# A change to a kernel

A Trainium2 kernel in raw Bass. Each change is traced through the code before it is run; then its result is given, and at the end why.

## The inputs

The reference program's inputs, by name, type and shape:

~~~text
r_item_emb_d128: float32 [2048, 128]
r_item_id: int32 [2048]
r_likes_level: int32 [2048]
r_views_level: int32 [2048]
r_item_seq: int32 [2048, 50]
L0_rec_item_table: float32 [91718, 128]
L0_rec_cate_table: float32 [11, 128]
L0_rec_mm_w: float32 [128, 128]
L0_rec_mm_b: float32 [128]
L0_rec_mm_ln_g: float32 [128]
L0_rec_mm_ln_b: float32 [128]
L0_rec_aw1: float32 [512, 64]
L0_rec_ab1: float32 [64]
L0_rec_aw2: float32 [64, 1]
L0_rec_ab2: float32 [1]
L0_rec_se_w1: float32 [5, 2]
L0_rec_se_b1: float32 [2]
L0_rec_se_w2: float32 [2, 5]
L0_rec_se_b2: float32 [5]
L0_rec_bil_W: float32 [4, 128, 128]
L0_rec_cross_K: float32 [2, 1920, 1920]
L0_rec_cross_bias: float32 [2, 1920]
L0_rec_w1: float32 [1920, 512]
L0_rec_b1: float32 [512]
L0_rec_ln1g: float32 [512]
L0_rec_ln1b: float32 [512]
L0_rec_w2: float32 [512, 256]
L0_rec_b2: float32 [256]
L0_rec_ln2g: float32 [256]
L0_rec_ln2b: float32 [256]
L0_rec_w3: float32 [256, 1]
L0_rec_b3: float32 [1]
~~~

## The kernel

This version passes the check below. Parts that the changes do not touch are left out, as marked.

~~~python
from contextlib import ExitStack
import concourse.bass as bass
from concourse import mybir
ALU = mybir.AluOpType
ACT = mybir.ActivationFunctionType
AX = mybir.AxisListType
F32 = mybir.dt.float32
F32R = mybir.dt.float32r
I32 = mybir.dt.int32
P = 128
EMB = 128
SEQ = 50
# ... lines 13 to 19 stand in the diff
NB = TPC * P
GRP = 10
SUB = 5
NG = SEQ // GRP
KG = 5
UNITS = FEATS // KG
# ... lines 26 to 32 stand in the diff
H2 = 256
RING = 4
WRING = 6
LOOK = RING - 1
FINAL = 9
SBUFS = 3
BANKS = 3
# ... lines 40 to 42 left out
DMA = 16
ROWS = {}
_at = 0
for _name, _n in (("mm_b", EMB), ("mm_g", EMB), ("mm_lb", EMB), ("ab1", HID), ("aw2", HID), ("b1", H1),
                  ("b2", H2), ("se_w1", 2 * FIELDS), ("se_b1", 2), ("se_w2", 2 * FIELDS), ("se_b2", FIELDS),
# ... lines 48 to 54 left out
for _name, _n in (("g1", 4), ("lb1", 4), ("g2", 2), ("lb2", 2), ("w3", 2 * TPC * TPC), ("cb", 2 * FEATS), ("ab1t", 1), ("aw2h", 2)):
# ... lines 56 to 58 left out
BLOCKS = 2 * FEATS * UNITS
STREAM = BLOCKS + FEATS
STEPS = 2 * FEATS
# ... lines 62 to 69 left out
        self.layer, self.n = (None, None) if chunk is None else divmod(k, FEATS)
# ... lines 71 to 75 left out
def make_plan():
# ... lines 77 to 84 left out
    for c in range(1, CHUNKS):
        at = open_steps + STEPS * (c - 1)
# ... lines 87 to 91 left out
        s, last = ks[0], ks[-1]
# ... lines 93 to 107 left out
def build(nc, idx_d, table_d, cate_d, embT_d, rows_d, cols_d, mmw_d, aw1_d, bil_d, kx_d, w1_d, w2_d, out_d, ntiles):
    assert sum(TILES) == ntiles
    with ExitStack() as ctx:
# ... lines 111 to 114 left out
        def sem(name):
            return ctx.enter_context(nc.semaphore(name))
        dnn_d = nc.dram_tensor("dnn_scratch", (ntiles, P, FEATS, P), F32, kind="Internal").ap()
        img_d = nc.dram_tensor("img_scratch", (ntiles, P, EMB), F32, kind="Internal").ap()
        xps = ps("xps", [P, BANKS + 1, 512])
        FCB = BANKS
        mps = xps[:, FCB, :]
# ... lines 122 to 128 left out
        tps2 = spare[:, 0:SUB * P]
# ... lines 130 to 132 left out
        x1f = sb("x1f", [P, TPC, FEATS, P])
        x0f = sb("x0f", [P, TPC, FEATS, P])
        assert nc.sbuf_base == x_at + 8 * TPC * FEATS * P
        X1l = nc.alloc_sbuf_tensor_at("X1l", [P, TPC, FEATS, P], F32R, offset=x_at)
        X0l = nc.alloc_sbuf_tensor_at("X0l", [P, TPC, FEATS, P], F32R, offset=x_at + 4 * TPC * FEATS * P)
        X0h = sb("X0h", [P, TPC, FEATS, P], F32R)
        X1h = sb("X1h", [P, TPC, FEATS, P], F32R)
        raw_at = -(-nc.sbuf_base // 32) * 32
        raw = sb("raw", [P, WRING, KG * P])
# ... lines 142 to 161 left out
        cb = tiny[:, 0:2]
# ... lines 163 to 181 left out
        dn = sb("dn", [P, TPC * H1 // P, P])
# ... lines 183 to 198 left out
        bil = sb("bil", [P, 4, EMB])
# ... lines 200 to 209 left out
        def col(name, k, n=1):
            a, _ = COLS[name]
            return cols[:, a + k:a + k + n]
# ... lines 213 to 229 left out
        raw_landed = [sem(f"raw_landed{i}") for i in range(WRING)]
        w_free = sem("w_free")
        x1_free = sem("x1_free")
        rows_landed = [sem(f"rows_landed{i}") for i in range(2)]
        split_free = sem("split_free")
        hi_done = sem("hi_done")
# ... lines 236 to 239 left out
        x_ready = sem("x_ready")
        x0_free = sem("x0_free")
        bank_free = sem("bank_free")
        mm_done = sem("mm_done")
# ... lines 244 to 250 stand in the diff
        S_free = sem("S_free")
        tp_ready = sem("tp_ready")
        tp_free = sem("tp_free")
# ... lines 254 to 264 left out
        scaled = sem("scaled")
# ... lines 266 to 279 left out
        dn_full = sem("dn_full")
# ... lines 281 to 291 left out
        TOTAL = CHUNKS * STREAM
# ... lines 293 to 296 left out
        ENDING = TOTAL - FINAL
# ... lines 298 to 302 left out
        def raw_slot(w):
            return w % WRING
# ... lines 305 to 308 left out
        def by_tile(x, c):
            return x.rearrange("p (t b) -> p t b", b=P)[:, 0:TILES[c], :]
# ... lines 311 to 321 left out
        def _(sp):
            sp.dma_start(idx_all[:, 0, :], idx_d[:, 0, :]).then_inc(idx_first, DMA)
            sp.dma_start(idx_all[:, 1:ntiles, :], idx_d[:, 1:ntiles, :]).then_inc(idx_in, DMA)
            sp.dma_start(dn[:].rearrange("p f b -> p (f b)"), embT_d).then_inc(img_in, DMA)
            sp.dma_start(mmw, mmw_d).then_inc(img_in, DMA)
            sp.dma_start(img_rows.rearrange("p q n -> p (q n)"), rows_d[:, 0:IMG_ROWS]).then_inc(img_in, DMA)
            sp.dma_start(rows[:], rows_d[:, IMG_ROWS:NROWS]).then_inc(consts_in, DMA)
            sp.dma_start(cols[:], cols_d).then_inc(consts_in, DMA)
            sp.dma_start(aw1, aw1_d.rearrange("(q p) n -> p q n", p=P)).then_inc(consts_in, DMA)
            sp.dma_start(bil[:], bil_d.rearrange("i d e -> d i e")).then_inc(late_in, DMA)
            sp.dma_start(w2[:], w2_d.rearrange("(k p) n -> p k n", p=P)).then_inc(late_in, DMA)
# ... lines 333 to 335 left out
            for w in range(ENDING):
                if w == TOTAL - STREAM + 2 * WRING:
                    sp.wait_ge(e_done, 1)
                    for f in range(ENDING, TOTAL):
                        sp.dma_start(final_slot(raw_final, f), source(f)).then_inc(final_landed, DMA)
                if w >= WRING:
                    sp.wait_ge(w_free, 1).then_inc(w_free, -1)
                src = source(w)
                sp.dma_start(raw[:, raw_slot(w), 0:width(w)], src).then_inc(raw_landed[raw_slot(w)], DMA)
            sp.wait_ge(out_stored, CHUNKS * DMA)
        @block.gpsimd
        def _(pool):
# ... lines 348 to 351 left out
            pool.wait_ge(idx_first, DMA)
            def gather(dst, table, t, s, landed):
# ... lines 354 to 356 left out
                ).then_inc(landed, DMA)
# ... lines 358 to 364 left out
            for t in range(ntiles):
                for g, (first, n) in enumerate(groups(t)):
                    if g == 2 and t + 1 < ntiles and t != LAST:
                        if t == 0:
                            pool.wait_ge(idx_in, DMA)
# ... lines 370 to 375 left out
                    for s in range(2 * n):
                        gather(e[:, first + s, :], table_d, t, first + s, there)
                        if t >= AHEAD and (s + 1) % SUB == 0:
                            pool.wait_ge(there, count - (GRP - s - 1) * DMA)
# ... lines 380 to 384 left out
        def _(pe):
            mm = nc.tensor.matmul
            def images():
                pe.wait_ge(img_in, 3 * DMA)
# ... lines 389 to 410 left out
            def hidden(shared=True, n=SUB):
                pe.wait_ge(te_ready, 1).then_inc(te_ready, -1)
                for a, b in ((0, 512), (512, SUB * P)) if n == SUB else ((0, n * P),):
                    if a and shared:
                        pe.wait_ge(hscore_free, 1).then_inc(hscore_free, -1)
                    for u in range(2):
                        last = mm(hsum[u * HID:(u + 1) * HID, a:b], A12[:], eT[:, u, a:b], start=True, stop=False)
                    if b == n * P:
                        last.then_inc(eT_free, 2)
                    for u in range(2):
                        last = mm(hsum[u * HID:(u + 1) * HID, a:b], A3[:], teT[:, u, a:b], start=False, stop=True)
                last.then_inc(h_ready, 1)
            def score(to=hscore, n=SUB):
                pe.wait_ge(hid_ready, 1).then_inc(hid_ready, -1)
                for s in range(n):
                    last = mm(to[:, 2 * s:2 * s + 2], hidT[:, s * P:(s + 1) * P], col("aw2h", 0, 2), start=True, stop=True)
                last.then_inc(score_ready, 1)
            def head_share(t):
# ... lines 429 to 431 left out
                mm(mps[:, P:2 * P], A02[:], tT[:, par, :], start=True, stop=True)
                mm(mps[:, 2 * P:2 * P + 1], tT[:, par, :], avec[:], start=True, stop=True).then_inc(m_ready, 1)
            def tail_turn2(t):
                pe.wait_ge(se_ready, 1).then_inc(se_ready, -1)
                pe.wait_ge(tp2_free, 1).then_inc(tp2_free, -1)
                for f in range(FIELDS):
                    last = nc.tensor.transpose(tps2[:, f * P:(f + 1) * P], S[:, t % SBUFS, f, :], ident[:])
                last.then_inc(tp2_ready, 1)
            def tail_turn(t):
                pe.wait_ge(se_ready, 1).then_inc(se_ready, -1)
                pe.wait_ge(tp_free, 1).then_inc(tp_free, -1)
# ... lines 443 to 455 stand in the diff
                if kg == 0:
                    pe.wait_ge(bank_free, 1).then_inc(bank_free, -1)
                w = c * STREAM + (layer * FEATS + n) * UNITS + kg
                low = raw_slot(w)
                pe.wait_ge(w_ready, 1).then_inc(w_ready, -1)
                for i in range(KG):
                    k = kg * KG + i
                    if n == 0:
                        pe.wait_ge(x_ready, 1).then_inc(x_ready, -1)
                    wh, wl = Wh[:, split_slot(w), i * P:(i + 1) * P], Wl[:, low, i * P:(i + 1) * P]
                    m0 = mm(out, wh, Xh[:, 0:T, k, :], start=(k == 0), stop=False)
                    m1 = mm(out, wh, Xl[:, 0:T, k, :], start=False, stop=False)
                    m2 = mm(out, wl, Xh[:, 0:T, k, :], start=False, stop=(k == FEATS - 1))
                    if i == 0:
                        m0.then_inc(split_free, 1)
                        if c and layer == 0 and n == 0 and kg == 0:
                            m1.then_inc(x0_free, 1)
                        if w:
                            m2.then_inc(w_free, 1)
                if kg == UNITS - 1:
                    m2.then_inc(mm_done, 1)
            def final_products(b):
                T = TILES[-1]
                for f in range(FINAL):
                    k = FEATS - FINAL + f
                    if b == 0:
                        pe.wait_ge(final_ready, 1).then_inc(final_ready, -1)
                        pe.wait_ge(x_ready, 1).then_inc(x_ready, -1)
                    w = ENDING + f
                    out, xh, xl = xps[:, b, :], X0h[:, b, k, :], X0l[:, b, k, :]
                    mm(out, xh, final_slot(hi_final, w), start=False, stop=False)
                    mm(out, xh, final_slot(lo_final, w), start=False, stop=False)
                    last = mm(out, xl, final_slot(hi_final, w), start=False, stop=(k == FEATS - 1))
                    if k == FEATS - 1:
                        last.then_inc(mm_done, 1)
                    if f == 0 and b > 1:
                        fc_w2(b - 2, b - 2)
# ... lines 493 to 498 stand in the diff
                whole = FEATS - FINAL if c == CHUNKS - 1 else FEATS
                for k, b in [(k, b) for k in range(whole) for b in tiles]:
                    if b == 0:
                        pe.wait_ge(w_ready, 1).then_inc(w_ready, -1)
                        pe.wait_ge(x_ready, 1).then_inc(x_ready, -1)
                    if k == 0 and b < BANKS:
                        pe.wait_ge(bank_free, 1).then_inc(bank_free, -1)
                    elif k == 0:
                        pe.wait_ge(bank4_free, 1).then_inc(bank4_free, -1)
                    w = c * STREAM + BLOCKS + k
                    s, low = split_slot(w), raw_slot(w)
                    out = xps[:, b, :]
                    xh, xl = X0h[:, b, k, :], X0l[:, b, k, :]
                    m0 = mm(out, xh, Wh[:, s, 0:H1], start=(k == 0), stop=False)
                    m1 = mm(out, xh, Wl[:, low, 0:H1], start=False, stop=False)
                    m2 = mm(out, xl, Wh[:, s, 0:H1], start=False, stop=(k == FEATS - 1))
                    if b == 0:
                        m0.then_inc(split_free, 1)
                        if c + 1 < CHUNKS and k:
                            m1.then_inc(x0_free, 1)
                    if b == 1:
                        m0.then_inc(w_free, 1)
                    if k == FEATS - 1 and b == 0:
                        m2.then_inc(mm_done, 1)
                if c + 1 < CHUNKS:
                    m2.then_inc(mm_done, 1)
                for b in range(T, BANKS):
                    pe.wait_ge(bank_free, 1).then_inc(bank_free, -1)
# ... lines 527 to 533 left out
            def fc_w2(j, bank=FCB):
# ... lines 535 to 537 left out
                for k in range(H1 // P):
                    last = mm(xps[:, bank, 0:H2], h1_T(j)[:, k, :], w2[:, k, :], start=(k == 0), stop=(k == H1 // P - 1))
                last.then_inc(fmm_ready, 1)
            def fc_turn2(js, bank=FCB):
# ... lines 542 to 544 left out
                for k in range(H2 // P):
                    for i, j in enumerate(js):
                        at = (len(js) * k + i) * P
                        last = nc.tensor.transpose(xps[:, bank, at:at + P], h2(j)[:, k * P:(k + 1) * P], ident[:])
                last.then_inc(fT_ready, 1)
            def fc_w3(T):
                pe.wait_ge(bank4_free, 1).then_inc(bank4_free, -1)
                for js in pairs(T):
                    pe.wait_ge(g_ready, 1).then_inc(g_ready, -1)
                    for j in js:
                        for k in range(H2 // P):
                            last = mm(mps[0:T, 0:P], col("w3", (k * TPC + j) * TPC, T), g2T([j], k)[:, 0, :],
                                      start=(j == 0 and k == 0), stop=(j == T - 1 and k == H2 // P - 1))
                last.then_inc(logits_ready, 1)
            def opening_step(p):
                if p.summed:
                    pe.wait_ge(hscore_free, 1).then_inc(hscore_free, -1)
                    score(hscore2, groups(p.summed[0])[p.summed[1]][1])
# ... lines 563 to 569 stand in the diff
                    transposes(*p.grp, 0)
                    transposes2(*p.grp, p.swing is not None)
                elif p.swing is not None:
                    head_turn()
                if p.share is not None:
                    head_share(p.share)
            def step(p):
                T, k = p.fc, p.k
                products(p.chunk, p.layer, p.n, 0)
                if T and 2 <= k < T + 2:
                    fc_turn1(k - 2)
# ... lines 581 to 587 stand in the diff
                if p.grp:
                    transposes(*p.grp, 1)
                elif p.swing is not None:
# ... lines 591 to 597 left out
                products(p.chunk, p.layer, p.n, 2)
                if T and 2 <= k < T + 2:
                    fc_w2(k - 2)
                if p.share is not None:
# ... lines 602 to 604 left out
                if p.lift is not None:
                    tail_turn(p.lift)
# ... lines 607 to 609 left out
            for p in opening:
                if p.lift == 0:
                    pe.wait_ge(late_in, 2 * DMA)
# ... lines 613 to 630 left out
        def _(act):
            af = nc.scalar.activation
            def done(ins):
                link(act, act_done, ins)
            def images():
                act.wait_ge(img_var, 1).then_inc(img_var, -1)
                af(img_sd, img_mv[:, :, 1], ACT.Sqrt, bias=eps[:]).then_inc(img_sd_ready, 1)
                act.wait_ge(img_norm, 1).then_inc(img_norm, -1)
                flat = dn[:].rearrange("p t n -> p (t n)")
                af(flat, flat, ACT.Gelu).then_inc(img_gelu, 1)
                act.wait_ge(img_gelu, 1).then_inc(img_gelu, -1)
                act.dma_start(img_d.rearrange("t p n -> p t n"), dn[:]).then_inc(img_stored, DMA)
                act.wait_ge(img_stored, DMA)
            def head_fetch(t):
                b = t % SBUFS
                act.dma_start(S[:, b, 3, :], img_d[t]).then_inc(img_landed[b], DMA)
# ... lines 647 to 652 left out
            def copy_eT2(swing, n):
                act.wait_ge(tp2_ready, 1).then_inc(tp2_ready, -1)
                act.wait_ge(eT_free, 1).then_inc(eT_free, -1)
                if swing is not None:
                    af(tT[:, swing % 2, :], gps2, ACT.Copy).then_inc(tT_ready, 1)
                done(af(eT[:, 1, 0:n * P], tps2[:, 0:n * P], ACT.Copy))
                act.sem_inc(tp2_free, 1)
                act.sem_inc(eT_ready, 1)
            def copy_tT(t):
                act.wait_ge(tp_ready, 1).then_inc(tp_ready, -1)
                done(af(tT[:, t % 2, :], gps, ACT.Copy))
                act.sem_inc(tp_free, 1)
                act.sem_inc(tT_ready, 1)
            def exps(t, g):
                first, n = groups(t)[g]
                act.wait_ge(sc_ready, 1).then_inc(sc_ready, -1)
                if g:
                    af(corr[:, g:g + 1], nmax[:, g - 1:g], ACT.Exp, scale=-1.0, bias=nmax[:, g:g + 1])
                done(af(pw[:, g % 2, 0:2 * n], sc[:, first:first + 2 * n], ACT.Exp, bias=nmax[:, g:g + 1], accum_out=gsum[:, g:g + 1]))
                act.sem_inc(p_ready, 1)
            def weigh(t, g):
                first, n = groups(t)[g]
                for s in range(2 * n):
                    x = e[:, first + s, :]
                    last = af(x, x, ACT.Copy, scale=pw[:, g % 2, s:s + 1])
                last.then_inc(weighed, 1)
            def tail_gate():
# ... lines 680 to 692 stand in the diff
                    done(af(dn[:, 0:FIELDS, :].rearrange("p s b -> p (s b)"), tps, ACT.Copy))
                    act.sem_inc(tp_free, 1)
                act.sem_inc(S_free, 1)
                act.sem_inc(seT_ready, 1)
# ... lines 697 to 712 stand in the diff
                if w == ENDING:
                    act.wait_ge(final_landed, FINAL * DMA)
                af(final_slot(hi_final, w), final_slot(raw_final, w), ACT.Copy).then_inc(hi_done, 1)
            def rows_load(c):
                act.wait_ge(x1_free, 1).then_inc(x1_free, -1)
                act.wait_ge(dnn_stored, DMA * (BASE[c] + TILES[c] - TILES[0]))
                for i, (a, b) in enumerate(LOADS):
                    act.dma_start(x1f[:, 0:TILES[c], a:b, :],
                                  dnn_d[BASE[c]:BASE[c] + TILES[c], :, a:b, :].rearrange("t p f b -> p t f b")).then_inc(rows_landed[i], DMA)
            def r_hi(c, k):
                for i, (a, _) in enumerate(LOADS):
                    if k == a:
                        act.wait_ge(rows_landed[i], c * DMA)
                act.wait_ge(x0_free, 1).then_inc(x0_free, -1)
                T = TILES[c]
                af(X0h[:, 0:T, k, :], x1f[:, 0:T, k, :], ACT.Copy).then_inc(hi_done, 1)
            def x_hi(c, layer, n):
                act.wait_ge(xnew_ready, 1).then_inc(xnew_ready, -1)
                Xh = X1h if layer == 0 else X0h
                af(Xh[:, 0:TILES[c], n, :], fresh(c, layer, n), ACT.Copy).then_inc(xhi_done, 1)
            def fc_sd(T):
                act.wait_ge(fvar_ready, 1).then_inc(fvar_ready, -1)
                af(fsd[:, 0:T], fmv[:, 0:T, 1], ACT.Sqrt, bias=eps[:]).then_inc(fsd_ready, 1)
            def fc_sd1(j):
                act.wait_ge(fvar_ready, 1).then_inc(fvar_ready, -1)
                af(fsd[:, j:j + 1], fmv[:, j, 1:2], ACT.Sqrt, bias=eps[:]).then_inc(fsd_ready, 1)
            def fc_gelu1(j, bank=FCB):
                act.wait_ge(fT_ready, 1).then_inc(fT_ready, -1)
                for k in range(H1 // P):
                    last = af(h1_T(j)[:, k, :], xps[:, bank, k * P:(k + 1) * P], ACT.Gelu, scale=col("g1", k), bias=col("lb1", k))
# ... lines 743 to 746 left out
            def fc_gelu2(js, bank=FCB):
                act.wait_ge(fT_ready, 1).then_inc(fT_ready, -1)
                n = len(js)
                for k in range(H2 // P):
                    last = af(g2T(js, k), xps[:, bank, n * k * P:n * (k + 1) * P].rearrange("p (t b) -> p t b", t=n),
                              ACT.Gelu, scale=col("g2", k), bias=col("lb2", k))
# ... lines 753 to 756 left out
            def fc_exp(c):
                T = TILES[c]
                act.wait_ge(logits_ready, 1).then_inc(logits_ready, -1)
                if c:
                    act.wait_ge(out_stored, c * DMA)
                done(af(probs[0:T, :], mps[0:T, 0:P], ACT.Exp, scale=-1.0, bias=neg_b3[0:T, :]))
                act.sem_inc(bank4_free, 1)
                act.sem_inc(lexp_ready, 1)
            def fc_out(c):
                act.wait_ge(probs_ready, 1).then_inc(probs_ready, -1)
                act.dma_start(out_d[BASE[c]:BASE[c] + TILES[c], :], probs[0:TILES[c], :]).then_inc(out_stored, DMA)
# ... lines 768 to 782 stand in the diff
                    copy_eT2(p.swing, n)
                elif p.swing is not None:
                    copy_tT(p.swing)
                if p.summed:
                    exps(*p.summed)
# ... lines 788 to 795 stand in the diff
                    r_hi(c, FEATS - 1)
                if T and k == T + 6:
# ... lines 798 to 800 left out
                if p.pair is not None:
                    tail_copy(p.pair)
                unit(c, 3 * k)
                if p.fetch is not None:
                    head_fetch(p.fetch)
# ... lines 806 to 812 stand in the diff
                if p.gate is not None:
                    tail_gate()
# ... lines 815 to 819 left out
                elif p.swing is not None:
# ... lines 821 to 826 left out
                if p.pair is not None:
                    tail_store(p.pair)
                if T and k in (1, T + 2):
                    fc_sd(T)
# ... lines 831 to 837 stand in the diff
                            final_hi(f)
                    else:
# ... lines 840 to 846 left out
            act.sem_inc(eT_free, 2)
            act.wait_ge(consts_ok, 1).then_inc(consts_ok, -1)
# ... lines 849 to 857 stand in the diff
                w1_stage(c)
            T = TILES[-1]
# ... lines 860 to 879 left out
        def _(dve):
            v = nc.vector
            def done(ins):
                link(dve, dve_done, ins)
            def images():
# ... lines 885 to 902 left out
                v.tensor_tensor(dn[:], dn[:], wide(2), ALU.add).then_inc(img_norm, 1)
            def head_aim(t):
                par, b = t % 2, t % SBUFS
                dve.wait_ge(img_landed[b], (t // SBUFS + 1) * DMA)
                dve.wait_ge(feat_landed[b], (t // SBUFS + 1) * (3 * DMA))
# ... lines 908 to 924 left out
            def times_target(t, n=SUB):
                par = t % 2
                dve.wait_ge(eT_ready, 2).then_inc(eT_ready, -2)
                if n == SUB:
                    v.tensor_tensor(teT[:].rearrange("p u (s b) -> p (u s) b", b=P), eT[:].rearrange("p u (s b) -> p (u s) b", b=P),
                                    tT[:, par:par + 1, :].to_broadcast([P, GRP, P]), ALU.mult).then_inc(te_ready, 1)
# ... lines 931 to 941 left out
            def softmax_max(t, g, scores=hscore):
# ... lines 943 to 952 left out
                v.tensor_scalar(nmax[:, g:g + 1], gmax[:], -1.0, before, ALU.mult, ALU.min).then_inc(sc_ready, 1)
# ... lines 954 to 962 left out
            def history(t, g):
# ... lines 964 to 968 left out
                done(v.tensor_reduce(hist[:] if g else acc[:, par, :], x, AX.X, ALU.add))
                dve.sem_inc(e_free, 1)
                if g:
                    done(v.scalar_tensor_tensor(out=acc[:, par, :], in0=acc[:, par, :], scalar=corr[:, g:g + 1],
                                                in1=hist[:], op0=ALU.mult, op1=ALU.add))
            def tail_fold(t):
                b = t % SBUFS
                done(v.tensor_scalar(S[:, b, 4, :], acc[:, t % 2, :], rinv[:], None, ALU.mult))
                done(v.tensor_reduce(z5[:, FIELDS - 1:FIELDS], S[:, b, FIELDS - 1, :], AX.X, ALU.add))
                last_w1 = row("se_w1").rearrange("p (j f) -> p j f", j=2)[:, :, FIELDS - 1]
                done(v.scalar_tensor_tensor(out=se2[:], in0=last_w1, scalar=z5[:, FIELDS - 1:FIELDS], in1=separt[:, t % 2, :],
                                            op0=ALU.mult, op1=ALU.add))
                w2v = row("se_w2").rearrange("p (f j) -> p f j", j=2)
                done(v.scalar_tensor_tensor(out=se10[:].rearrange("p (f j) -> p f j", j=2),
                                            in0=se2[:].rearrange("p (o j) -> p o j", o=1).to_broadcast([P, FIELDS, 2]),
                                            scalar=0.0, in1=w2v, op0=ALU.max, op1=ALU.mult))
                done(v.tensor_reduce(g5[:], se10[:].rearrange("p (f j) -> p f j", j=2), AX.X, ALU.add))
                done(v.tensor_tensor(g5[:], g5[:], row("se_b2"), ALU.add))
                dve.sem_inc(gate_ready, 1)
            def tail_gate_apply(t):
                b = t % SBUFS
                dve.wait_ge(gexp_ready, 1).then_inc(gexp_ready, -1)
                done(v.tensor_scalar(g5[:], g5[:], 1.0, None, ALU.add))
                done(v.reciprocal(g5[:], g5[:]))
# ... lines 993 to 1022 stand in the diff
                v.tensor_tensor(Wl[:, rs, 0:n], raw[:, rs, 0:n], Wh[:, slot, 0:n].bitcast(F32),
                                ALU.subtract).then_inc(lo_done, 1)
            def final_lo(w):
                dve.wait_ge(hi_done, 1).then_inc(hi_done, -1)
                v.tensor_tensor(final_slot(lo_final, w), final_slot(raw_final, w), final_slot(hi_final, w).bitcast(F32),
                                ALU.subtract).then_inc(final_ready, 1)
            def w_out():
                dve.wait_ge(lo_done, 1).then_inc(lo_done, -1)
                dve.sem_inc(w_ready, 1)
            def r_lo(c, k):
                T = TILES[c]
# ... lines 1034 to 1049 stand in the diff
                if layer == 1:
                    done(v.tensor_tensor(xn, xn, X1h[:, 0:T, n, :].bitcast(F32), ALU.add))
                    done(v.tensor_tensor(xn, xn, X1l[:, 0:T, n, :].bitcast(F32), ALU.add))
                dve.sem_inc(xnew_ready, 1)
# ... lines 1054 to 1068 stand in the diff
                done(v.bn_aggr(fmv[:, j, :], fstats[:]))
            def fc_rstd(T):
                dve.wait_ge(fsd_ready, 1).then_inc(fsd_ready, -1)
                done(v.reciprocal(frstd[:, 0:T], fsd[:, 0:T]))
            def fc_norm(j, x):
                return v.tensor_scalar(x, x, fmv[:, j, 0:1], frstd[:, j:j + 1], ALU.subtract, ALU.mult)
# ... lines 1075 to 1078 left out
            def fc_bias2(j, bank=FCB):
                dve.wait_ge(fmm_ready, 1).then_inc(fmm_ready, -1)
                done(v.tensor_tensor(h2(j), xps[:, bank, 0:H2], row("b2"), ALU.add))
# ... lines 1082 to 1089 left out
            def fc_probs(c):
                x = probs[0:TILES[c], :]
                dve.wait_ge(lexp_ready, 1).then_inc(lexp_ready, -1)
                done(v.tensor_scalar(x, x, 1.0, None, ALU.add))
                v.reciprocal(x, x).then_inc(probs_ready, 1)
            def h1_bias(b):
                done(v.tensor_tensor(h1[:, b, :], xps[:, b, :], row("b1"), ALU.add))
                dve.sem_inc(bank_free if b < BANKS else bank4_free, 1)
            def h1_rest(c):
                dve.wait_ge(mm_done, 1).then_inc(mm_done, -1)
                for b in range(1, TILES[c]):
                    h1_bias(b)
                if TILES[c] < BANKS:
                    dve.sem_inc(bank_free, BANKS - TILES[c])
            def opening_step(p):
                if p.neg is not None:
                    head_neg(p.neg)
                if p.summed:
                    softmax_max(*p.summed, hscore2)
                if p.open:
                    hidden_max(p.open[0], groups(p.open[0])[p.open[1]][1])
# ... lines 1111 to 1119 stand in the diff
                    tail_fold(p.fold)
                if p.gate is not None:
# ... lines 1122 to 1129 stand in the diff
                if c and k == 0:
                    r_lo(c, FEATS - 1)
                if prev:
# ... lines 1133 to 1143 left out
                if p.neg is not None:
# ... lines 1145 to 1155 left out
                        dve.sem_inc(e_done, 1)
                unit(c, 3 * k + 1)
                if prev:
# ... lines 1159 to 1165 stand in the diff
                unit_out(c, 3 * k + 2)
                if T and k == T + 6:
                    fc_probs(c - 1)
                if p.gate is not None:
                    tail_gate_apply(p.gate)
                if p.fold is not None:
                    tail_fold(p.fold)
                if p.aim is not None:
# ... lines 1174 to 1184 left out
            def w1_stage(c):
                for k in range(FEATS):
# ... lines 1187 to 1190 left out
                    if k == FEATS - 1 and c + 1 < CHUNKS:
                        dve.wait_ge(mm_done, 1).then_inc(mm_done, -1)
# ... lines 1193 to 1203 left out
            dve.sem_inc(bank_free, BANKS)
# ... lines 1205 to 1207 left out
            dve.wait_ge(consts_in, (NCONST - 1) * DMA)
            done(v.tensor_tensor(A02[:, 0:HID], aw1[:, 0, :], aw1[:, 2, :], ALU.add))
            done(v.tensor_copy(A02[:, HID:2 * HID], A02[:, 0:HID]))
            part = x1f[:, 0, 2, 0:HID]
            done(v.tensor_tensor(part, A02[:, 0:HID], row("aw2"), ALU.mult))
            done(v.tensor_reduce(avec[:], part, AX.X, ALU.add))
            done(v.tensor_tensor(part, row("ab1"), row("aw2"), ALU.mult))
            done(v.tensor_reduce(aconst[:], part, AX.X, ALU.add))
            done(v.tensor_tensor(aconst[:], aconst[:], row("ab2"), ALU.add))
            done(v.tensor_scalar(neg_b3, row("b3"), -1.0, None, ALU.mult))
            done(v.tensor_scalar(row("se_w1"), row("se_w1"), 1.0 / EMB, None, ALU.mult))
            done(v.tensor_copy(A3[:], aw1[:, 3, :]))
            done(v.tensor_tensor(A12[:], aw1[:, 1, :], aw1[:, 2, :], ALU.subtract))
            done(v.tensor_scalar(col("cb", 0, FEATS), col("cb", 0, FEATS), 1.0, None, ALU.add))
            dve.sem_inc(consts_ok, 2)
            dve.wait_ge(idx_first, DMA)
            dve.wait_ge(idx_in, DMA)
# ... lines 1225 to 1234 stand in the diff
                w1_stage(c)
            c, T = CHUNKS - 1, TILES[-1]
            def rstd(j):
                dve.wait_ge(fsd_ready, 1).then_inc(fsd_ready, -1)
                done(v.reciprocal(frstd[:, j:j + 1], fsd[:, j:j + 1]))
            def stats1(j):
                dve.wait_ge(mm_done, 1).then_inc(mm_done, -1)
# ... lines 1242 to 1266 left out
            if T < BANKS:
                dve.sem_inc(bank_free, BANKS - T)
# ... lines 1269 to 1312 left out
~~~

## The check

Each version is built for the chip and then run in the instruction-level simulator with its race detector on. The run must end, and the outputs must be finite and agree with the reference within bounds. A version can fail by a data race, a semaphore race, a deadlock, NaN or inf, wrong values, a read of memory that it has not written, or a refusal by the build. The simulator fills memory that was never written with NaN and refuses most reads of bytes that still belong to an earlier tile.

## Change 1, to the kernel above

~~~diff
--- before.py
+++ after.py
@@ -13,7 +13,7 @@
 HID = 64
 FIELDS = 5
 FEATS = FIELDS + FIELDS * (FIELDS - 1) // 2
-TILES = (4, 4, 4, 4)
+TILES = (2, 4, 4, 4, 2)
 CHUNKS = len(TILES)
 BASE = tuple(sum(TILES[:c]) for c in range(CHUNKS))
 TPC = max(TILES)
@@ -26,7 +26,7 @@
 EVEN = tuple((g * GRP, SUB) for g in range(NG))
 TAPER = EVEN[:NG - 1] + (((NG - 1) * GRP, 3), ((NG - 1) * GRP + 6, 2))
 LAST = TILES[0] - 1
-AHEAD = TILES[0] + 1
+AHEAD = TILES[0] + TILES[1]
 def groups(t):
     return TAPER if t == LAST else EVEN
 H1 = 512
@@ -244,7 +244,6 @@
         xnew_ready = sem("xnew_ready")
         xhi_done = sem("xhi_done")
         dnn_stored = sem("dnn_stored")
-        dn_free = sem("dn_free")
         feat_landed = [sem(f"feat_landed{i}") for i in range(SBUFS)]
         e_landed = [sem(f"e_landed{i}") for i in range(NG)]
         e_last = sem("e_last")
@@ -443,13 +442,53 @@
                 for f in range(FIELDS):
                     last = nc.tensor.transpose(tps[:, f * P:(f + 1) * P], S[:, t % SBUFS, f, :], ident[:])
                 last.then_inc(tp_ready, 1)
-            def tail_bilinear():
+            def tail_bilinear(t):
                 pe.wait_ge(seT_ready, 1).then_inc(seT_ready, -1)
                 pe.wait_ge(bank4_free, 1).then_inc(bank4_free, -1)
+                x = x0f[:, t] if t < TILES[0] else dn
                 for i in range(4):
-                    last = mm(mps[:, i * P:(i + 1) * P], bil[:, i, :], dn[:, i, :], start=True, stop=True)
+                    last = mm(mps[:, i * P:(i + 1) * P], bil[:, i, :], x[:, i, :], start=True, stop=True)
                 last.then_inc(m_ready, 1)
+            def first_products(layer, n, kg):
+                x, T = (x0f, x1f)[layer], TILES[0]
+                out = by_tile(xps[:, n % BANKS, :], 0)
+                if kg == 0:
+                    pe.wait_ge(bank_free, 1).then_inc(bank_free, -1)
+                w = (layer * FEATS + n) * UNITS + kg
+                rs = raw_slot(w)
+                pe.wait_ge(raw_landed[rs], DMA).then_inc(raw_landed[rs], -DMA)
+                for i in range(KG):
+                    k = kg * KG + i
+                    if n == 0:
+                        pe.wait_ge(x_ready, 1).then_inc(x_ready, -1)
+                    last = mm(out, raw[:, rs, i * P:(i + 1) * P], x[:, 0:T, k, :], start=(k == 0), stop=(k == FEATS - 1))
+                    if i == 0 and w:
+                        last.then_inc(w_free, 1)
+                if kg == UNITS - 1:
+                    last.then_inc(mm_done, 1)
+            def first_w1():
+                T = TILES[0]
+                assert 1 < T < BANKS
+                for k in range(FEATS):
+                    w = BLOCKS + k
+                    rs = raw_slot(w)
+                    pe.wait_ge(raw_landed[rs], DMA).then_inc(raw_landed[rs], -DMA)
+                    pe.wait_ge(x_ready, 1).then_inc(x_ready, -1)
+                    for b in range(T):
+                        if k == 0:
+                            pe.wait_ge(bank_free, 1).then_inc(bank_free, -1)
+                        last = mm(xps[:, b, :], x0f[:, b, k, :], raw[:, rs, 0:H1], start=(k == 0), stop=(k == FEATS - 1))
+                        if b == 0:
+                            last.then_inc(w_free, 1)
+                        if b == 1 and k < FEATS - 1:
+                            last.then_inc(x0_free, 1)
+                last.then_inc(mm_done, 2)
+                for b in range(T, BANKS):
+                    pe.wait_ge(bank_free, 1).then_inc(bank_free, -1)
             def products(c, layer, n, kg):
+                if c == 0:
+                    first_products(layer, n, kg)
+                    return
                 Xh, Xl = (X0h, X0l) if layer == 0 else (X1h, X1l)
                 T = TILES[c]
                 out = by_tile(xps[:, n % BANKS, :], c)
@@ -493,6 +532,9 @@
                     if f == 5 and b:
                         fc_turn1(b - 1, b - 1)
             def w1_products(c):
+                if c == 0:
+                    first_w1()
+                    return
                 T = TILES[c]
                 assert T > 1
                 tiles = [b for b in (0, 1, 3, 2) if b < T]
@@ -563,7 +605,7 @@
                 if p.open:
                     hidden(False, groups(p.open[0])[p.open[1]][1])
                 if p.pair is not None:
-                    tail_bilinear()
+                    tail_bilinear(p.pair)
                 if p.lift is not None:
                     tail_turn2(p.lift)
                 if p.grp:
@@ -581,7 +623,7 @@
                 if p.open:
                     hidden()
                 if p.pair is not None:
-                    tail_bilinear()
+                    tail_bilinear(p.pair)
                 if p.grp:
                     transposes(*p.grp, 0)
                 products(p.chunk, p.layer, p.n, 1)
@@ -680,13 +722,11 @@
                 act.wait_ge(gate_ready, 1).then_inc(gate_ready, -1)
                 af(g5[:], g5[:], ACT.Exp, scale=-1.0).then_inc(gexp_ready, 1)
             def tail_copy(t, opened=False):
-                if 0 < t <= TILES[0]:
-                    act.wait_ge(dn_free, 1).then_inc(dn_free, -1)
-                elif t:
+                if t > TILES[0]:
                     act.wait_ge(dnn_stored, DMA * (t - TILES[0]))
                 if opened:
                     act.wait_ge(tp2_ready, 1).then_inc(tp2_ready, -1)
-                    done(af(dn[:, 0:FIELDS, :].rearrange("p s b -> p (s b)"), tps2, ACT.Copy))
+                    done(af(x0f[:, t, 0:FIELDS, :].rearrange("p s b -> p (s b)"), tps2, ACT.Copy))
                     act.sem_inc(tp2_free, 1)
                 else:
                     act.wait_ge(tp_ready, 1).then_inc(tp_ready, -1)
@@ -697,16 +737,10 @@
             def tail_store(t):
                 act.wait_ge(dn_full, 1).then_inc(dn_full, -1)
                 act.dma_start(dnn_d[t], dn[:, 0:FEATS, :]).then_inc(dnn_stored, DMA)
-            def tail_hi(j):
-                act.wait_ge(dn_full, 1).then_inc(dn_full, -1)
-                a = FIELDS if j == LAST else 0
-                af(X0h[:, j, a:FEATS, :], dn[:, a:FEATS, :], ACT.Copy).then_inc(hi_done, 1)
-            def tail_hi_fields(j):
-                af(X0h[:, j, 0:FIELDS, :], dn[:, 0:FIELDS, :], ACT.Copy).then_inc(hi_done, 1)
             def w_hi(w):
                 rs, n = raw_slot(w), width(w)
                 act.wait_ge(raw_landed[rs], DMA).then_inc(raw_landed[rs], -DMA)
-                if w >= LOOK:
+                if w >= STREAM + LOOK:
                     act.wait_ge(split_free, 1).then_inc(split_free, -1)
                 af(Wh[:, split_slot(w), 0:n], raw[:, rs, 0:n], ACT.Copy).then_inc(hi_done, 1)
             def final_hi(w):
@@ -768,15 +802,13 @@
             def load_table(func):
                 done(af(warm, eps[:], func))
             def unit(c, b):
-                if c * STREAM + b + LOOK < ENDING:
+                if STREAM <= c * STREAM + b + LOOK < ENDING:
                     w_hi(c * STREAM + b + LOOK)
             def opening_step(p):
                 if p.fetch is not None:
                     head_fetch(p.fetch)
                 if p.lift is not None:
                     tail_copy(p.lift, opened=True)
-                    if p.lift == LAST:
-                        tail_hi_fields(p.lift)
                 if p.grp:
                     n = groups(p.grp[0])[p.grp[1]][1]
                     copy_eT(0, n)
@@ -788,8 +820,6 @@
                     weigh(*p.summed)
                 if p.gate is not None:
                     tail_gate()
-                if p.pair is not None:
-                    tail_hi(p.pair)
             def step(p):
                 c, k, T = p.chunk, p.k, p.fc
                 if c and k == 0:
@@ -806,7 +836,7 @@
                 if p.summed:
                     exps(*p.summed)
                     weigh(*p.summed)
-                if p.n or p.layer:
+                if c and (p.n or p.layer):
                     x_hi(*((c, p.layer, p.n - 1) if p.n else (c, 0, FEATS - 1)))
                 if p.grp:
                     copy_eT(0)
@@ -831,7 +861,7 @@
             def w1_stage(c):
                 for k in range(FEATS):
                     unit(c, BLOCKS + k)
-                    if k == 0:
+                    if c and k == 0:
                         x_hi(c, 1, FEATS - 1)
                     if c == CHUNKS - 1:
                         for f in finals(k):
@@ -849,9 +879,6 @@
             images()
             for p in opening:
                 opening_step(p)
-                if p.k == 6:
-                    for w in range(LOOK):
-                        w_hi(w)
             for c in range(CHUNKS):
                 for p in chunks[c]:
                     step(p)
@@ -993,30 +1020,24 @@
                 done(v.tensor_tensor(S[:, b, :, :], S[:, b, :, :],
                                      g5[:].rearrange("p (f o) -> p f o", o=1).to_broadcast([P, FIELDS, EMB]), ALU.mult))
                 dve.sem_inc(se_ready, 1)
-            def tail_pairs():
+            def tail_pairs(t):
+                x = x0f[:, t] if t < TILES[0] else dn
                 dve.wait_ge(m_ready, 1).then_inc(m_ready, -1)
+                if t == LAST:
+                    dve.sem_inc(x_ready, FIELDS)
                 at = FIELDS
                 for i in range(4):
                     n = FIELDS - 1 - i
-                    v.tensor_tensor(dn[:, at:at + n, :], dn[:, i + 1:FIELDS, :],
+                    v.tensor_tensor(x[:, at:at + n, :], x[:, i + 1:FIELDS, :],
                                     mps[:, i * P:(i + 1) * P].rearrange("p (o b) -> p o b", o=1).to_broadcast([P, n, P]),
                                     ALU.mult).then_inc(dve_done, 1)
                     at += n
                 dve.wait_ge(dve_done, 4).then_inc(dve_done, -4)
                 dve.sem_inc(bank4_free, 1)
-                dve.sem_inc(dn_full, 1)
-            def tail_lo(j):
-                a = FIELDS if j == LAST else 0
-                dve.wait_ge(hi_done, 1).then_inc(hi_done, -1)
-                hi = X0h[:, j, a:FEATS, :].bitcast(F32)
-                done(v.tensor_tensor(X0l[:, j, a:FEATS, :], dn[:, a:FEATS, :], hi, ALU.subtract))
-                if j == LAST:
+                if t >= TILES[0]:
+                    dve.sem_inc(dn_full, 1)
+                elif t == LAST:
                     dve.sem_inc(x_ready, FEATS - FIELDS)
-                dve.sem_inc(dn_free, 1)
-            def tail_lo_fields(j):
-                dve.wait_ge(hi_done, 1).then_inc(hi_done, -1)
-                hi = X0h[:, j, 0:FIELDS, :].bitcast(F32)
-                v.tensor_tensor(X0l[:, j, 0:FIELDS, :], dn[:, 0:FIELDS, :], hi, ALU.subtract).then_inc(x_ready, FIELDS)
             def w_lo(w):
                 rs, slot, n = raw_slot(w), split_slot(w), width(w)
                 dve.wait_ge(hi_done, 1).then_inc(hi_done, -1)
@@ -1034,16 +1055,38 @@
                 dve.wait_ge(hi_done, 1).then_inc(hi_done, -1)
                 v.tensor_tensor(X0l[:, 0:T, k, :], x1f[:, 0:T, k, :], X0h[:, 0:T, k, :].bitcast(F32),
                                 ALU.subtract).then_inc(x_ready, 1)
+            def first_scale(layer, n):
+                T = TILES[0]
+                dve.wait_ge(mm_done, 1).then_inc(mm_done, -1)
+                v.scalar_tensor_tensor(out=(x1f, x0f)[layer][:, 0:T, n, :], in0=by_tile(xps[:, n % BANKS, :], 0),
+                                       scalar=col("cb", layer * FEATS + n), in1=x0f[:, 0:T, n, :], op0=ALU.add, op1=ALU.mult).then_inc(scaled, 1)
+            def first_end(layer, n):
+                T = TILES[0]
+                dve.wait_ge(scaled, 1).then_inc(scaled, -1)
+                dve.sem_inc(bank_free, 1)
+                if layer == 1:
+                    done(v.tensor_tensor(x0f[:, 0:T, n, :], x0f[:, 0:T, n, :], x1f[:, 0:T, n, :], ALU.add))
+                dve.sem_inc(x_ready, 1)
+                if layer == 1 and n == FEATS - 1:
+                    dve.sem_inc(x1_free, 1)
             def x_sum(c, layer, n):
+                if c == 0:
+                    return
                 T = TILES[c]
                 v.tensor_tensor(fresh(c, layer, n), X0h[:, 0:T, n, :].bitcast(F32), X0l[:, 0:T, n, :].bitcast(F32),
                                 ALU.add).then_inc(sum_done, 1)
             def x_scale(c, layer, n):
+                if c == 0:
+                    first_scale(layer, n)
+                    return
                 dve.wait_ge(sum_done, 1).then_inc(sum_done, -1)
                 dve.wait_ge(mm_done, 1).then_inc(mm_done, -1)
                 v.scalar_tensor_tensor(out=fresh(c, layer, n), in0=by_tile(xps[:, n % BANKS, :], c), scalar=col("cb", layer * FEATS + n),
                                        in1=fresh(c, layer, n), op0=ALU.add, op1=ALU.mult).then_inc(scaled, 1)
             def x_end(c, layer, n):
+                if c == 0:
+                    first_end(layer, n)
+                    return
                 T, xn = TILES[c], fresh(c, layer, n)
                 dve.wait_ge(scaled, 1).then_inc(scaled, -1)
                 dve.sem_inc(bank_free, 1)
@@ -1054,15 +1097,17 @@
                 if layer == 1 and n == FEATS - 1 and c + 1 < CHUNKS:
                     dve.sem_inc(x1_free, 1)
             def x_lo(c, layer, n):
+                if c == 0:
+                    return
                 T = TILES[c]
                 Xh, Xl = (X1h, X1l) if layer == 0 else (X0h, X0l)
                 dve.wait_ge(xhi_done, 1).then_inc(xhi_done, -1)
                 v.tensor_tensor(Xl[:, 0:T, n, :], fresh(c, layer, n), Xh[:, 0:T, n, :].bitcast(F32), ALU.subtract).then_inc(x_ready, 1)
             def unit(c, b):
-                if c * STREAM + b + LOOK < ENDING:
+                if STREAM <= c * STREAM + b + LOOK < ENDING:
                     w_lo(c * STREAM + b + LOOK)
             def unit_out(c, b):
-                if c * STREAM + b + LOOK < ENDING:
+                if STREAM <= c * STREAM + b + LOOK < ENDING:
                     w_out()
             def fc_stats(j, x):
                 done(v.bn_stats(fstats[:], x))
@@ -1111,9 +1156,7 @@
                 if p.grp:
                     times_target(p.grp[0], groups(p.grp[0])[p.grp[1]][1])
                 if p.pair is not None:
-                    if p.pair == LAST:
-                        tail_lo_fields(p.pair)
-                    tail_pairs()
+                    tail_pairs(p.pair)
                 for q in p.sums:
                     history(*q)
                 if p.fold is not None:
@@ -1122,8 +1165,6 @@
                     tail_gate_apply(p.gate)
                 if p.aim is not None:
                     head_aim(p.aim)
-                if p.pair is not None:
-                    tail_lo(p.pair)
             def step(p):
                 c, k, T = p.chunk, p.k, p.fc
                 prev = (c, p.layer, p.n - 1) if p.n else (c, 0, FEATS - 1) if p.layer else None
@@ -1159,7 +1200,7 @@
                     x_lo(*prev)
                 unit_out(c, 3 * k + 1)
                 if p.pair is not None:
-                    tail_pairs()
+                    tail_pairs(p.pair)
                 if p.grp:
                     times_target(p.grp[0])
                 unit(c, 3 * k + 2)
@@ -1225,10 +1266,6 @@
             images()
             for p in opening:
                 opening_step(p)
-                if p.k == 6:
-                    for w in range(LOOK):
-                        w_lo(w)
-                        w_out()
             for c in range(CHUNKS):
                 for p in chunks[c]:
                     step(p)
~~~

### Trace

1. The diff in order.
- `TILES` becomes (2, 4, 4, 4, 2): sum 16, CHUNKS 5, BASE 0, 2, 6, 10, 14, TPC 4, `LAST` 1, `AHEAD` 6.
- `dn_free` goes.
- `tail_bilinear(t)` reads `x0f[:, t]` or `dn`.
- `first_products` and `first_w1` multiply fp32 `raw` with `x0f`/`x1f` for chunk 0.
- ACT: `tail_copy` writes `x0f` in the opening; `tail_hi`, `tail_hi_fields` and the `LOOK` prefill go; `unit` and `x_hi` skip chunk 0; the `split_free` threshold moves to STREAM + LOOK.
- DVE: `tail_pairs(t)`, `first_scale` and `first_end` come in; `tail_lo` and its prefill go; `x_sum` and `x_lo` are empty for chunk 0.

2. Constants. FEATS = 15, UNITS = 3, BLOCKS = 90, STREAM = 105, LOOK = 3. `LAST` = 1, so tile 1 is tapered. `sum(TILES) == ntiles` holds for 16. `first_w1` asserts 1 < 2 < 3.

3. Legality of the new matmuls. `raw` is F32 and so is `x0f`; moving columns are 2*128 = 256 in `first_products` and 512 in `first_w1`, one bank each, stationary 128 columns. `hidden` already streams 512 columns. `first_scale` has one PSUM input, one SBUF input and a `[P, 1]` pointer, all on partitions 0 to 127; shapes [128, 2, 128] agree.

4. Aliases. `x1f` is followed by `x0f`, and the assert places them at `x_at`; `X1l` lies on `x1f` and `X0l` on `x0f`. Does chunk 1's split overwrite `x0f` while PE reads it? `r_lo(1, k)` writes `X0l[:, 0:4, k]`, the bytes of `x0f[:, :, k]`. It follows `hi_done` from `r_hi`, which waits `x0_free`. `first_w1` raises that on the b = 1 matmul of k, k = 0..13: 14 increments. The 15th comes from chunk 1's first `m1`, after all of `first_w1`. The Trainium skill's TensorE page states that matmuls complete in program order, so each increment covers both tiles of its k. Closed.

5. `x1f` reuse. `rows_load(1)` waits `x1_free`, raised in `first_end(1, 14)` after `done(...)` has finished reading `x1f`, and after `first_scale(1, 14)` waited `mm_done` of PE's last read of `x1f`. It then needs `dnn_stored` 16*(2+4-2) = 64, four stores, tiles 2 to 5. Closed.

6. Opening writers of `x0f`. Tile 0: ACT copies fields 0 to 4, `seT_ready` lets PE read, `m_ready` lets DVE write 5 to 14, `dve_done` 4 is waited. Tile 1: the same, with `x_ready` +5 at `m_ready`, when fields are landed, and +10 after the four products. PE's n = 0 takes 15. Tile 0 was complete earlier in DVE order, so k = 0 sees both tiles. Whether setup views such as `aw1` or `mmw` share `x0f` stands in left-out lines; `tail_copy(0)` follows `se_ready`, which DVE raises in the opening, after its constants and `images()`.

7. `dn`. Tile 2 is the first to use it; `images()` on ACT waits `img_stored` before the opening. Tile 3 waits `dnn_stored` 16, tile 4 waits 32. `dn_full` is raised only for t >= 2, and the only remaining wait is `tail_store`. The removed `dn_free` waits and increments went together. That the opening lifts only tiles 0 and 1 is set by left-out planning lines; its old `tail_hi` wrote `X0h[:, j]` for opening pairs only, which agrees.

8. Arithmetic. Layer 0: x1 = (W x0 + cb) * x0, where the first 15 `cb` have had 1 added. Layer 1: `x0f` = (W x1 + cb) * x0, then + x1. Layer 1 matmuls read only `x1f`, so the in-place write to `x0f[n]` meets no PE reader: `first_scale(1, 0)` waits `mm_done` of step 15, past every layer 0 read. Each `scaled` is waited before the add. `x_ready` per layer is 15, matching n = 0 of layer 1 and the 15 waits of `first_w1`.

9. Banks. `first_products` takes one `bank_free` per n; `first_end` returns one. `first_w1` takes two for b = 0, 1 and one for `range(2, 3)`; `h1_bias(0)` and `h1_bias(1)` return two, `h1_rest(0)` adds BANKS - 2 = 1. `mm_done` +2 meets DVE's wait at k = 14 and that of `h1_rest`. Both come after all matmuls of both banks, so no bank is read under a PE write.

10. `w_free`. w = 1..89 increments at i = 0, w = 90..104 at b = 0, each after the previous unit's last matmul; chunk 1 continues at w = 105. SP's load of w >= 6 takes one, so w = 6 follows the release of unit 0. The increment at w = 104 frees 103, and 105 frees 104. Balanced. `w_free` and `x0_free` sit on different matmuls, and `mm_done` on one without `x0_free`.

11. `raw_landed` now has two consumers. Could ACT take an increment meant for PE? `w_hi(105)` is issued at k = 12 of `w1_stage(0)`, slot 105 % 6 = 3; PE's previous user there is w = 99, k = 9. Nothing in `unit` holds ACT back: `split_free` is not waited below 108. The hold must come from `r_hi(1, ...)` in the same loop; its calls stand in lines left out. What shows: `r_hi(c, FEATS - 1)` is in step 0 of the next chunk, and 14 `x0_free` come during `first_w1`, so 14 calls belong to this stage of 15 trips.

12. With `r_hi(1, k-1)` at trips 1 to 14, ACT has passed 11 `x0_free` before trip 12, so PE has completed k = 10 and its decrement for w = 99 is past. Trip 13: w = 106 follows w = 100, k = 10, while k = 11 is complete. Trip 14: w = 107 follows 101, k = 11, with k = 12 complete. Then w = 108 follows 102 after 15 frees, and its `split_free` wait needs the m0 of w = 105. The order holds with one trip to spare, on a spacing inferred, not printed.

13. Split ring. w = 105, 106, 107 go unguarded into three of the four slots, none used before; 108 takes the first `split_free`. The guards `STREAM <= ... < ENDING` agree on ACT and DVE, so `hi_done`, `lo_done` and `w_ready` stay paired. `x_hi` is skipped with `xnew_ready` and `xhi_done` for chunk 0 alone.

14. Entering chunk 0. PE no longer waits `w_ready`, only `raw_landed`. Could it write banks 0 to 2 while `spare` is read? Its first matmul still needs `x_ready`, now raised after `m_ready` in the same DVE step where `tail_lo_fields` stood. ACT's copy from `tps2` is before `seT_ready`. No earlier entry is opened.

15. Last chunk with T = 2. `final_products` for b = 0, 1: `fc_turn1(0, 0)` at b = 1, no `fc_w2`. `if T < BANKS: dve.sem_inc(bank_free, BANKS - T)` pairs with PE's `range(T, BANKS)`. The remaining epilogue is in left-out lines, written in T as far as printed. `AHEAD` = 6 leaves tile 5 without the wait after each `SUB` gathers, while tile 4 did not have that wait before either; the `there` count stays DMA per gather.

16. Weighing. No printed line gives a fault. The riskiest new access is ACT's wait on `raw_landed[3]` for w = 105 beside PE's for w = 99, closed by `act.wait_ge(x0_free, 1)` in `r_hi` under the inferred spacing. The next risk is the unprinted epilogue at T = 2. If it fails, a semaphore race or a deadlock would be the likely form. The forecast is a pass.

Verdict before the run: it passes the check (chance of passing: 75 in 100).

### Result

The version passed the check. It also gave the right result on a Trainium2 chip.

## Why change 1 passed

A near version failed with a semaphore race:

~~~text
SemaphoreRace: DVE (I-19014) increments semaphore 135:x_ready from 0 to 10 and is not ordered after PE (I-4230)'s wait for it >= 1, which can be met by Activation (I-14570) (incremented it to 5) and also by this update: on hardware the wait may pass after either.
~~~

From that version to this one:

~~~diff
--- before.py
+++ after.py
@@ -810,6 +810,4 @@
                 if p.lift is not None:
                     tail_copy(p.lift, opened=True)
-                    if p.lift == LAST:
-                        act.sem_inc(x_ready, FIELDS)
                 if p.grp:
                     n = groups(p.grp[0])[p.grp[1]][1]
@@ -1026,4 +1024,6 @@
                 x = x0f[:, t] if t < TILES[0] else dn
                 dve.wait_ge(m_ready, 1).then_inc(m_ready, -1)
+                if t == LAST:
+                    dve.sem_inc(x_ready, FIELDS)
                 at = FIELDS
                 for i in range(4):
~~~

Chunk 0's `first_products` waits `x_ready` fifteen times on PE while the opening is still raising it. Tile 1 raises it in two parts: five fields, then ten pair products.

The near version raised the first part on ACT with `act.sem_inc(x_ready, FIELDS)` and the second on DVE. Its message says PE's wait for `>= 1` can be met by Activation's update to 5 and also by DVE's step "from 0 to 10". ACT raised `seT_ready` inside `tail_copy`, ahead of its `x_ready`, so DVE's ten could come before ACT's five. DVE's update was ordered neither after ACT's nor after the wait, so the wait did not show which of the two had met it.

In this version `tail_pairs` does both. `dve.sem_inc(x_ready, FIELDS)` stands ahead of the products and `dve.sem_inc(x_ready, FEATS - FIELDS)` behind `dve.wait_ge(dve_done, 4)`, on one queue, so the five always precede the ten.

The fields are ready by then: ACT's copy is `done` before `seT_ready`, PE reads it in `tail_bilinear`, and DVE has passed `m_ready`. The kernel before the change also raised both parts on DVE, in `tail_lo_fields` and `tail_lo`.

The deciding rule comes from the message and the pass: an increment that could also meet a wait must be ordered after that wait or, as here, after the increment meant to meet it. DVE's ten is still not ordered after PE's wait; it is ordered after the five.

The trace in hindsight. Step 6 comes nearest: it records +5 at `m_ready`, then +10 after the products, with data order. It does not ask which engines raise `x_ready`, the point on which the near version failed. 

Steps 11 and 12 rest on unprinted `r_hi` calls, as the trace says, and steps 7 and 15 on planning and epilogue lines left out. Recounted: w = 105 and 99 share slot 3; eleven `x0_free` before trip 12 cover k = 0 to 10; `dnn_stored` is 64.

The pass settles, for the checker, the `raw_landed` doubt in step 12 and the T = 2 epilogue doubt in step 15. The chip run gave the right result.

To carry over. When a change drops a stage that fed a counted semaphore, list every engine that now increments it; if two engines raise it in parts, check that each increment is ordered after any wait it could wrongly meet, or after the increment meant to meet that wait.
